# A change to a kernel

A Trainium2 kernel in raw Bass. Each change is traced through the code before it is run; then its result is given, and at the end why.

## The inputs

The reference program's inputs, by name, type and shape:

~~~text
L0_attn_x: float32 [1, 2048, 128]
L0_attn_Wq: float32 [128, 1024]
L0_attn_Wk: float32 [128, 1024]
L0_attn_Wv: float32 [128, 1024]
L0_attn_Wo: float32 [1024, 128]
L0_attn_W_feat: float32 [64, 128]
L0_ffn_Wr1: float32 [128, 32]
L0_ffn_br1: float32 [32]
L0_ffn_Wr2: float32 [32, 8]
L0_ffn_br2: float32 [8]
L0_ffn_Ws1: float32 [128, 512]
L0_ffn_bs1: float32 [512]
L0_ffn_Ws2: float32 [512, 128]
L0_ffn_bs2: float32 [128]
L0_ffn_We1: float32 [8, 128, 512]
L0_ffn_be1: float32 [8, 512]
L0_ffn_We2: float32 [8, 512, 128]
L0_ffn_be2: float32 [8, 128]
~~~

## The kernel

This version passes the check below. Parts that the changes do not touch are left out, as marked.

~~~python
from contextlib import ExitStack
import concourse.bass as bass
import concourse.mybir as mybir
# ... lines 4 to 9 stand in the diff
P = 128
HD = 64
NF = 128
HG = 4
NCHUNK = 16
UNIT = 4
TU = UNIT * P
EV = HD + 1
LN_EPS = 1e-5
EPS = 1e-6
def build(nc, x, Wq, Wk, Wv, Wo, W_feat, Wr1, br1, Wr2, br2, Ws1, bs1, Ws2, bs2, We1, be1, We2, be2, out):
    T, C = x.shape[1], x.shape[2]
    H = Wq.shape[1] // HD
    NG = H // HG
    GW = HG * HD
    NU = NCHUNK // UNIT
# ... lines 26 to 35 stand in the diff
        def sem(name):
            return ctx.enter_context(nc.semaphore(name))
        x_sb = sb("x_sb", [P, NCHUNK, C])
        xn = sb("xn", [P, NCHUNK, C])
        xT_hi = sb("xT_hi", [P, T], F32R)
        xT_lo = sb("xT_lo", [P, T], F32R)
        ident = sb("ident", [P, P])
# ... lines 43 to 46 left out
        w_raw = sb("w_raw", [P, 3, GW])
        w_hi = sb("w_hi", [P, 3, GW], F32R)
# ... lines 49 to 71 stand in the diff
        top = sb("top", [P, NCHUNK, 8])
        top_at = sb("top_at", [P, NCHUNK, 8], U32)
        top_e = sb("top_e", [P, NCHUNK, 2])
# ... lines 75 to 92 stand in the diff
        w_in = [sem("wq_in"), sem("wk_in"), sem("wv_in")]
        wo_in, wf_in = sem("wo_in"), sem("wf_in")
        r_in, b_in, e2_in, bd_in = sem("r_in"), sem("b_in"), sem("e2_in"), sem("bd_in")
        e1_in = [sem("e1_in0"), sem("e1_in1")]
        out_done = sem("out_done")
        consts_done = sem("consts_done")
        bd_zero = sem("bd_zero")
        half_done = sem("half_done")
        eps_done, rstd_done = sem("eps_done"), sem("rstd_done")
        r_split = sem("r_split")
        w_hi_done = [sem("wq_hi_done"), sem("wk_hi_done"), sem("wv_hi_done")]
        w_split = [sem("wq_split"), sem("wk_split"), sem("wv_split")]
        hi_done = sem("hi_done")
        e1_split = sem("e1_split")
# ... lines 107 to 111 left out
        w_done, wt_ready, wt_done = sem("w_done"), sem("wt_ready"), sem("wt_done")
        proj_ready, q_copied, q_squared = sem("proj_ready"), sem("q_copied"), sem("q_squared")
        feat_ready, phi_done = sem("feat_ready"), sem("phi_done")
        score_ready, masked = sem("score_ready"), sem("masked")
# ... lines 116 to 144 stand in the diff
                sp.dma_start(x_sb[:, u * UNIT:(u + 1) * UNIT, :], x_d[:, u * UNIT:(u + 1) * UNIT, :]).then_inc(x_in[u], 16)
            for j, (src, arrived) in enumerate(((Wq, w_in[0]), (Wk, w_in[1]), (Wv, w_in[2]))):
                sp.dma_start(w_raw[:, j, :], src[:, 0:GW]).then_inc(arrived, 16)
            sp.wait_ge(bd_zero, 1)
            sp.dma_start(wr1[:, 0:R], Wr1).then_inc(r_in, 16)
# ... lines 150 to 171 stand in the diff
            for u in range(NU):
                sp.wait_ge(res_done, u + 1)
                sp.dma_start(out_d[:, u * UNIT:(u + 1) * UNIT, :], x_sb[:, u * UNIT:(u + 1) * UNIT, :]).then_inc(out_done, 16)
            sp.wait_ge(out_done, 16 * NU)
        @block.gpsimd
        def _(pool):
            nc.gpsimd.memset(ident[:, :], 0.0).then_inc(consts_done, 1)
            nc.gpsimd.memset(minus_half[:, :], -0.5)
# ... lines 180 to 193 stand in the diff
            nc.gpsimd.tensor_tensor(rstd[:, :], rstd[:, :], minus_half[:, :], ALU.pow).then_inc(rstd_done, 1)
            splits = [0]
            def split(hi, lo, raw):
                nc.gpsimd.tensor_copy(hi, raw).then_inc(hi_done, 1)
                splits[0] += 1
# ... lines 199 to 211 stand in the diff
                nc.tensor.matmul(dst, l_hi, r_hi, start=start, stop=False)
                nc.tensor.matmul(dst, l_hi, r_lo, start=False, stop=False)
                return nc.tensor.matmul(dst, l_lo, r_hi, start=False, stop=stop)
            pe.wait_ge(consts_done, 2)
            for u in range(NU):
                pe.wait_ge(xn_done, u + 1)
                for c in range(UNIT):
                    last = nc.tensor.transpose(bank[u][:, c * P:(c + 1) * P], xn[:, u * UNIT + c, :], ident[:, :])
                last.then_inc(xt_ready, 1)
            pe.wait_ge(r_split, 1)
# ... lines 222 to 228 stand in the diff
                    pe.wait_ge(rh_done, n // UNIT + 1)
                last = nc.tensor.matmul(bank[0][:, n * E:(n + 1) * E],
# ... lines 231 to 237 stand in the diff
                if attends:
                    if c == 0:
                        pe.wait_ge(phi_done, n * 2 + 2 * UNIT)
                    for h in range(HG):
# ... lines 242 to 249 left out
                def feature(h):
                    j = n + FEAT_AHEAD
                    s = (i + FEAT_AHEAD) % 2
                    if h == 0:
                        pe.wait_ge(q_squared, j + 1)
                    if not isinstance(j, int) or j > 0:
# ... lines 256 to 262 stand in the diff
                if attends and i > 0:
                    pe.wait_ge(st_done, g * (NCHUNK - 1) + i)
# ... lines 265 to 271 stand in the diff
                        pe.wait_ge(xlo_done, NU)
                    if b == 0 and t0 == 0:
                        pe.wait_ge(w_split[0], g + (i + PROJ_AHEAD) // NCHUNK + 1)
# ... lines 275 to 281 left out
                if attends:
                    pe.wait_ge(masked, n + 1)
                    if c == 0:
                        pe.wait_ge(v_done, n + UNIT)
                    for h in range(HG):
# ... lines 287 to 293 stand in the diff
                    for h in range(HG):
                        last = nc.tensor.matmul(STATE[:, h * EV:(h + 1) * EV], k_tok[:, h, :], v1[:, u, c, h, :],
                                                start=True, stop=True)
                    if i == 0:
# ... lines 298 to 304 stand in the diff
                    if i > -FEAT_AHEAD:
                        pe.wait_ge(v_done, n + FEAT_AHEAD)
                    last = mm3(VY[:, 0:GW], xT_hi[:, j * P:(j + 1) * P], xT_lo[:, j * P:(j + 1) * P],
                               w_hi[:, 2, :], w_lo[:, 2, :])
# ... lines 309 to 315 left out
            def output(g, i, dst):
                pe.wait_ge(yt_done, g * NCHUNK + (i + 1))
                for p in range(2):
                    last = nc.tensor.matmul(dst[:, 384:384 + C], yT[:, p, :], wo[:, bass.ds(g * 2 + p, 1), :],
                                            start=(p == 0), stop=(p == 1))
# ... lines 321 to 367 stand in the diff
                act.wait_ge(xt_ready, u + 1)
                nc.scalar.copy(xT_hi[:, u * TU:(u + 1) * TU], bank[u][:, :]).then_inc(xhi_done, 1)
            for j in range(3):
                act.wait_ge(w_in[j], 16)
                nc.scalar.copy(w_hi[:, j, :], w_raw[:, j, :]).then_inc(w_hi_done[j], 1)
            act.wait_ge(r_in, 64)
            for u in range(NU):
# ... lines 375 to 381 stand in the diff
                    act.wait_ge(w_in[j], g * 16 + 32)
                    act.wait_ge(vy_ready if j == 2 else proj_ready, g * NCHUNK + slots)
                    nc.scalar.copy(w_hi[:, j, :], w_raw[:, j, :]).then_inc(w_hi_done[j], 1)
                if 0 <= i < NCHUNK - 1:
                    act.wait_ge(ktok_ready, g * (NCHUNK - 1) + (i + 1))
                    nc.scalar.copy(k_tok[:, :, :], KTOK[:, :]).then_inc(ktok_done, 1)
                def features(h):
# ... lines 389 to 402 stand in the diff
                        act.wait_ge(yt_ready, n + 1)
                    if i == -FEAT_AHEAD:
                        act.wait_ge(consts_done, 5)
                    nc.scalar.copy(v1[:, (i + FEAT_AHEAD) // UNIT % 2, i % UNIT, :, 0:HD],
                                   VY[:, 0:GW].rearrange("p (h d) -> p h d", d=HD)).then_inc(v_done, 1)
                if i >= 0:
                    act.wait_ge(yt_ready, n + 1)
                    nc.scalar.copy(yT[:, :, :], VY[:, GW:2 * GW]).then_inc(yt_done, 1)
            def after(g):
                pass
            def between(i):
                if i == 2:
                    act.wait_ge(lgs_done, 1)
                    nc.scalar.activation(gate[:, :, :], gate[:, :, :], ACT.Exp).then_inc(ex_done, 1)
# ... lines 417 to 436 stand in the diff
            def link(ins):
                chain[0] += 1
                ins.then_inc(dve, 1)
                vec.wait_ge(dve, chain[0])
# ... lines 441 to 463 left out
            for j in range(3):
                vec.wait_ge(w_hi_done[j], 1)
                nc.vector.tensor_tensor(w_lo[:, j, :], w_raw[:, j, :], w_hi[:, j, :].bitcast(F32),
# ... lines 467 to 473 stand in the diff
                    vec.wait_ge(w_hi_done[j], g + 2)
                    nc.vector.tensor_tensor(w_lo[:, j, :], w_raw[:, j, :], w_hi[:, j, :].bitcast(F32),
                                            ALU.subtract).then_inc(w_split[j], 1)
# ... lines 477 to 484 stand in the diff
                    nc.vector.tensor_copy(stack[HD:P, s, 1, :], PROJ[HD:P, :]).then_inc(q_copied, 1)
                if i >= 0:
                    vec.wait_ge(outp_ready, n + 1)
# ... lines 488 to 507 left out
            def after(g):
                vec.wait_ge(st_ready, g * (NCHUNK + 1) + (NCHUNK + 1))
                gather(NCHUNK - 1, OUT)
            def bc(a, k=E):
                return a.unsqueeze(2).to_broadcast([P, NCHUNK, k])
            def between(i):
                if i == 1:
                    vec.wait_ge(lg_done, 1)
                    link(nc.vector.tensor_reduce(row1[:, :], gate[:, :, :], AX.X, ALU.max))
                    nc.vector.tensor_tensor(gate[:, :, :], gate[:, :, :], bc(row1[:, :]), ALU.subtract).then_inc(lgs_done, 1)
                if i == 3:
                    vec.wait_ge(ex_done, 1)
                    link(nc.vector.tensor_reduce(row1[:, :], gate[:, :, :], AX.X, ALU.add))
                    link(nc.vector.reciprocal(row1[:, :], row1[:, :]))
                    link(nc.vector.tensor_tensor(gate[:, :, :], gate[:, :, :], bc(row1[:, :]), ALU.mult))
                    for n in range(NCHUNK):
                        last = nc.vector.max(top[:, n, :], gate[:, n, :])
                    link(last)
                    nc.vector.tensor_tensor(row2[:, :], top[:, :, 1], top[:, :, 0], ALU.subtract).then_inc(d_done, 1)
                if i == 4:
                    for n in range(NCHUNK):
                        last = nc.vector.max_index(top_at[:, n, :], top[:, n, :], gate[:, n, :])
                    link(last)
                    link(nc.vector.tensor_copy(top_e[:, :, :], top_at[:, :, 0:2]))
                if i == 6:
# ... lines 533 to 568 stand in the diff
def kernel(**inputs):
# ... lines 570 to 577 left out
        args.append(nc.dram_tensor(name, a.shape, mybir.dt.from_np(a.dtype), kind="ExternalInput").ap())
    shape = arrays['L0_attn_x'].shape
# ... lines 580 to 582 left out
~~~

## The check

Each version is built for the chip and then run in the instruction-level simulator with its race detector on. The run must end, and the outputs must be finite and agree with the reference within bounds. A version can fail by a data race, a semaphore race, a deadlock, NaN or inf, wrong values, a read of memory that it has not written, or a refusal by the build. The simulator fills memory that was never written with NaN and refuses most reads of bytes that still belong to an earlier tile.

## Change 1, to the kernel above

~~~diff
--- before.py
+++ after.py
@@ -4,6 +4,7 @@
 F32 = mybir.dt.float32
 F32R = mybir.dt.float32r
 U32 = mybir.dt.uint32
+I32 = mybir.dt.int32
 ALU = mybir.AluOpType
 ACT = mybir.ActivationFunctionType
 AX = mybir.AxisListType
@@ -26,10 +27,15 @@
     R = Wr1.shape[1]
     E, _, I = We1.shape
     IB = I // P
-    NX = E + 1
-    assert T == NCHUNK * P and C == P and W_feat.shape == (HD, NF)
+    TOP = 2
+    TILES = TOP * NCHUNK + E - 1
+    SHIFT = P.bit_length() - 1
+    RING = 3
+    assert TILES % RING == 0 and T == NCHUNK * P and C == P and W_feat.shape == (HD, NF)
     x_d = x.rearrange("a (n p) c -> p (a n) c", p=P)
     out_d = out.rearrange("a (n p) c -> p (a n) c", p=P)
+    x_slots = nc.dram_tensor("x_slots", (TILES * P, C), F32, kind="Internal").ap()
+    y_slots = nc.dram_tensor("y_slots", (TILES * P, C), F32, kind="Internal").ap()
     with ExitStack() as ctx:
         def sb(name, shape, dt=F32):
             return ctx.enter_context(nc.sbuf_tensor(name, shape, dt))
@@ -49,23 +55,35 @@
         w_lo = sb("w_lo", [P, 3, GW], F32R)
         wo = sb("wo", [P, H * HD // P, C])
         wf_q = sb("wf_q", [P, 2, NF])
-        stack = sb("stack", [P, 2, 2, TU])
-        phi = sb("phi", [P, 2, 2, HG, TU])
+        area = sb("area", [P, 5 * HG * TU])
+        phi = area[:, 0:4 * HG * TU].rearrange("p (u a h t) -> p u a h t", u=2, a=2, h=HG)
+        stack = area[:, 4 * HG * TU:].rearrange("p (s h t) -> p s h t", s=2, h=2)
+        hr = area[0:R + 1, 0:T]
+        x_tiles = area[:, 0:TILES * C].rearrange("p (n c) -> p n c", c=C)
+        y_tiles = area[:, TILES * C:2 * TILES * C].rearrange("p (n c) -> p n c", c=C)
+        hid = area[:, TILES * C:TILES * C + 2 * I * UNIT].rearrange("p (s b t) -> p s b t", s=2, b=IB)
         v1 = sb("v1", [P, 2, UNIT, HG, EV])
-        causal = sb("causal", [P, HG, P])
-        probs = sb("probs", [P, HG, P])
-        k_tok = sb("k_tok", [P, HG, NF])
-        state = sb("state", [P, 2, HG, EV])
+        causal = sb("causal", [P, P])
         den = sb("den", [P, HG])
-        y = sb("y", [P, HG, HD])
-        yT = sb("yT", [P, 2, P])
+        places, used = {}, 0
+        for name, size in (("probs", HG * P), ("k_tok", HG * NF), ("state", 2 * HG * EV), ("y", HG * HD), ("yT", 2 * P)):
+            places[name] = slice(used, used + size)
+            used += size
+        small = sb("small", [P, used])
+        probs = small[:, places["probs"]].rearrange("p (h q) -> p h q", h=HG)
+        k_tok = small[:, places["k_tok"]].rearrange("p (h f) -> p h f", h=HG)
+        state = small[:, places["state"]].rearrange("p (s h e) -> p s h e", s=2, h=HG)
+        y = small[:, places["y"]].rearrange("p (h d) -> p h d", h=HG)
+        yT = small[:, places["yT"]].rearrange("p (b t) -> p b t", b=2)
+        h_tile = small[:, 0:RING * I].rearrange("p (s i) -> p s i", s=RING)
+        hT_tile = small[:, RING * I:(RING + 1) * I].rearrange("p (b t) -> p b t", b=IB)
         s_sum = sb("s_sum", [P, NCHUNK, C])
         wr1 = sb("wr1", [P, P])
-        wr1_hi = sb("wr1_hi", [P, P], F32R)
-        wr1_lo = sb("wr1_lo", [P, P], F32R)
+        xg_hi = sb("xg_hi", [P, RING, P], F32R)
+        xg_lo = sb("xg_lo", [P, RING, P], F32R)
+        wr1_hi, wr1_lo = xg_hi[:, 0, :], xg_lo[:, 0, :]
         br1_c = sb("br1_c", [R, 1])
         wr2 = sb("wr2", [R + 1, E])
-        hr = sb("hr", [R + 1, T])
         gate = sb("gate", [P, NCHUNK, E])
         row1 = sb("row1", [P, NCHUNK])
         row2 = sb("row2", [P, NCHUNK])
@@ -75,18 +93,34 @@
         tp = sb("tp", [P, 2, NCHUNK])
         iota_e = sb("iota_e", [P, NCHUNK, E])
         wtok = sb("wtok", [P, NCHUNK, E])
+        chosen = sb("chosen", [P, TOP, NCHUNK, E])
         wtmp = sb("wtmp", [P, NCHUNK, E])
+        before = sb("before", [P, P])
+        ones = sb("ones", [P, P])
+        ranks = sb("ranks", [P, 2, NCHUNK, E])
+        upto = sb("upto", [P, NCHUNK, E])
+        count_i = sb("count_i", [P, E], I32)
+        tiles_of = sb("tiles_of", [P, E])
+        tile_end = sb("tile_end", [P, E])
+        slot_base = sb("slot_base", [P, E])
+        slot_f = sb("slot_f", [P, TOP, NCHUNK])
+        slot = sb("slot", [P, TOP, NCHUNK], U32)
+        iota_t = sb("iota_t", [P, TILES, E - 1])
+        expert_f = sb("expert_f", [P, TILES])
+        expert = sb("expert", [P, TILES], I32)
         wtokT = sb("wtokT", [P, P])
         be2_bd = sb("be2_bd", [P, NCHUNK, C])
         bs2_b = sb("bs2_b", [P, C])
         e1_raw = sb("e1_raw", [P, 2, I])
-        e1_hi = sb("e1_hi", [P, NX, I], F32R)
-        e1_lo = sb("e1_lo", [P, NX, I], F32R)
-        e1_rows = sb("e1_rows", [P, P])
-        e1_b = sb("e1_b", [P, NX, IB])
-        e2 = sb("e2", [P, NX, IB, C])
-        hid = [phi[:, k // 2, k % 2, :, :] for k in range(3)]
+        e1_hi = sb("e1_hi", [P, E + 1, I], F32R)
+        e1_lo = sb("e1_lo", [P, E + 1, I], F32R)
+        s1_rows = sb("s1_rows", [P, P])
+        s1_b = sb("s1_b", [P, IB])
+        e1_b = sb("e1_b", [P, E, I])
+        e2 = sb("e2", [P, E + 1, IB, C])
         acc = xn
+        x_ring = e1_raw[:, 0, 0:RING * C].rearrange("p (s c) -> p s c", c=C)
+        got = e1_raw[:, :, :].rearrange("p a (b k c) -> p (a b) k c", b=2, k=TOP)
         bank = [ctx.enter_context(nc.psum_tensor(f"bank{i}", [P, 512], F32)) for i in range(8)]
         PROJ, VY, FEAT, SCORE, KTOK, OUT, STATE = bank[0], bank[1], bank[2:4], bank[4], bank[5], bank[6], bank[7]
         x_in = [sem(f"x_in{i}") for i in range(NU)]
@@ -116,29 +150,57 @@
         ktok_ready, ktok_done = sem("ktok_ready"), sem("ktok_done")
         outp_ready, y_done = sem("outp_ready"), sem("y_done")
         vy_ready, v_done, yt_ready, yt_done = sem("vy_ready"), sem("v_done"), sem("yt_ready"), sem("yt_done")
-        den_done, m_done, lgs_done = sem("den_done"), sem("m_done"), sem("lgs_done")
+        den_done, lgs_done = sem("den_done"), sem("lgs_done")
         st_ready, st_done, s_added = sem("st_ready"), sem("st_done"), sem("s_added")
+        chosen_done, rank_ready, rank_done, slots_done = sem("chosen_done"), sem("rank_ready"), sem("rank_done"), sem("slots_done")
+        experts_done, scattered, zeroed = sem("experts_done"), sem("scattered"), sem("zeroed")
+        xg_in = [sem(f"xg_in{i}") for i in range(RING)]
         h_ready, h_done = sem("h_ready"), sem("h_done")
         o_ready, o_done = sem("o_ready"), sem("o_done")
-        g_done, res_done = sem("g_done"), sem("res_done")
+        t_placed, t_ready, t_hi, t_lo = sem("t_placed"), sem("t_ready"), sem("t_hi"), sem("t_lo")
+        l1_ready, l1_biased, l1_done = sem("l1_ready"), sem("l1_biased"), sem("l1_done")
+        ht_ready, ht_done = sem("ht_ready"), sem("ht_done")
+        l2_ready, l2_done = sem("l2_ready"), sem("l2_done")
+        stored, gathered, combined = sem("stored"), [sem(f"gathered{i}") for i in range(4)], sem("combined")
+        g_done, m_done, res_done = sem("g_done"), sem("m_done"), sem("res_done")
         block = ctx.enter_context(nc.Block())
-        LAST = NG * NCHUNK
         FEAT_AHEAD, PROJ_AHEAD = 4, 5
-        def over_groups(eng, step, after, between=None):
-            for n in range(-PROJ_AHEAD, 0):
-                step(0, n)
-            with eng.Fori(0, NG - 1) as g:
+        def group_0(step, after, between):
+            for i in range(-PROJ_AHEAD, NCHUNK):
+                step(0, i, NCHUNK)
+                if i >= 0:
+                    between(i)
+            after(0)
+        def other_groups(eng, step, after, between):
+            end = NG * NCHUNK
+            for i in range(-PROJ_AHEAD, 0):
+                step(1, i, end)
+            with eng.Fori(1, NG - 1) as g:
                 for i in range(NCHUNK):
-                    step(g, i)
+                    step(g, i, end)
                 after(g)
             for i in range(NCHUNK):
-                step(NG - 1, i)
-                if between is not None:
-                    between(i)
+                step(NG - 1, i, end)
+                between(i)
             after(NG - 1)
-        def ahead(g, i, by):
-            return i + by >= 0 and not (isinstance(g, int) and g * NCHUNK + i + by >= LAST)
+        def ahead(g, i, by, end):
+            return i + by >= 0 and not (isinstance(g, int) and g * NCHUNK + i + by >= end)
+        def nothing(i):
+            pass
+        L1_AHEAD, X_AHEAD = 2, 3
+        def over_tiles(eng, turn):
+            for s in range(-X_AHEAD, 0):
+                turn(s, s % RING)
+            with eng.Fori(0, TILES // RING - 1) as r:
+                for k in range(RING):
+                    turn(r * RING + k, k)
+            for k in range(RING):
+                turn(TILES - RING + k, k)
+        def within(s, by):
+            return not isinstance(s, int) or 0 <= s + by < TILES
         RESPLIT = {9: (0, 14), 11: (1, 16), 12: (2, 16)}
+        GATE_STEP = 12
+        ZERO_DMAS = -(-TILES // NCHUNK)
         @block.sync
         def _(sp):
             for u in range(NU):
@@ -150,22 +212,36 @@
             sp.dma_start(br1_c[:, :], br1.rearrange("(r a) -> r a", a=1)).then_inc(r_in, 16)
             sp.dma_start(wr2[0:R, :], Wr2).then_inc(r_in, 16)
             sp.dma_start(wr2[R:R + 1, :], br2.rearrange("(a e) -> a e", a=1)).then_inc(r_in, 16)
-            sp.dma_start(e1_rows[0:IB, :], bs1.rearrange("(b p) -> b p", p=P)).then_inc(b_in, 16)
-            sp.dma_start(e1_rows[IB:NX * IB, :], be1.rearrange("e (b p) -> (e b) p", p=P)).then_inc(b_in, 16)
             sp.dma_start(wf_q[0:HD, 0, :], W_feat).then_inc(wf_in, 16)
             sp.dma_start(wf_q[HD:P, 1, :], W_feat).then_inc(wf_in, 16)
             sp.dma_start(wo[:, :, :], Wo.rearrange("(b p) c -> p b c", p=P)).then_inc(wo_in, 16)
-            for e in range(NX):
+            for j, src in enumerate((Wq, Wk, Wv)):
+                sp.wait_ge(w_split[j], 1)
+                sp.dma_start(w_raw[:, j, :], src[:, GW:2 * GW]).then_inc(w_in[j], 16)
+            sp.wait_ge(bd_zero, 2)
+            slots_by_row = x_slots.rearrange("(p n) c -> p n c", p=P)
+            for n in range(0, TILES, NCHUNK):
+                w = min(NCHUNK, TILES - n)
+                sp.dma_start(slots_by_row[:, n:n + w, :], be2_bd[:, 0:w, :]).then_inc(zeroed, 16)
+            for e in range(E + 1):
                 if e >= 2:
                     sp.wait_ge(e1_split, e - 1)
-                sp.dma_start(e1_raw[:, e % 2, :], Ws1 if e == 0 else We1[e - 1]).then_inc(e1_in[e % 2], 16)
+                sp.dma_start(e1_raw[:, e % 2, :], Ws1 if e == E else We1[e]).then_inc(e1_in[e % 2], 16)
+            sp.dma_start(s1_rows[0:IB, :], bs1.rearrange("(b p) -> b p", p=P)).then_inc(b_in, 16)
             sp.dma_start(bs2_b[:, :], bs2.rearrange("(a c) -> a c", a=1).broadcast_to([P, C])).then_inc(b_in, 16)
-            sp.dma_start(e2[:, 0, :, :], Ws2.rearrange("(b p) c -> p b c", p=P)).then_inc(e2_in, 16)
-            sp.dma_start(e2[:, 1:NX, :, :], We2.rearrange("e (b p) c -> p e b c", p=P)).then_inc(e2_in, 16)
-            sp.wait_ge(bd_zero, 2)
+            sp.dma_start(e1_b[:, :, :], be1.rearrange("(a e) i -> a e i", a=1).broadcast_to([P, E, I])).then_inc(b_in, 16)
+            sp.dma_start(e2[:, 0:E, :, :], We2.rearrange("e (b p) c -> p e b c", p=P)).then_inc(e2_in, 16)
+            sp.dma_start(e2[:, E, :, :], Ws2.rearrange("(b p) c -> p b c", p=P)).then_inc(e2_in, 16)
+            sp.wait_ge(zeroed, 16 * ZERO_DMAS)
             for n in range(NCHUNK):
                 sp.dma_start(be2_bd[n * E:(n + 1) * E, n, :], be2).then_inc(bd_in, 16)
-            with sp.Fori(0, NG - 1) as g:
+            sp.wait_ge(scattered, 16 * TOP * NCHUNK)
+            sp.wait_ge(s_added, NCHUNK)
+            per = TILES // RING
+            for m in range(RING):
+                sp.dma_start(x_tiles[:, m * per:(m + 1) * per, :],
+                             x_slots[m * per * P:(m + 1) * per * P, :].rearrange("(n p) c -> p n c", p=P)).then_inc(xg_in[m], 16)
+            with sp.Fori(1, NG - 1) as g:
                 for j, src in enumerate((Wq, Wk, Wv)):
                     sp.wait_ge(w_split[j], g + 1)
                     sp.dma_start(w_raw[:, j, :], src[:, bass.ds((g + 1) * GW, GW)]).then_inc(w_in[j], 16)
@@ -180,14 +256,20 @@
             pool.wait_ge(consts_done, 1)
             nc.gpsimd.affine_select(out=ident[:, :], in_=ident[:, :], compare_op=ALU.not_equal, fill=1.0, base=0,
                                     pattern=[[-1, P]], channel_multiplier=1).then_inc(consts_done, 1)
-            nc.gpsimd.memset(e1_rows[:, :], 0.0)
+            nc.gpsimd.memset(s1_rows[:, :], 0.0)
             nc.gpsimd.memset(wr1[:, :], 0.0).then_inc(bd_zero, 1)
+            nc.gpsimd.memset(ones[:, :], 1.0)
+            nc.gpsimd.memset(before[:, :], 1.0)
+            nc.gpsimd.iota(iota_t[:, :, :], pattern=[[1, TILES], [0, E - 1]], base=0, channel_multiplier=0,
+                           allow_small_or_imprecise_dtypes=True)
             nc.gpsimd.iota(iota_e[:, :, :], pattern=[[0, NCHUNK], [1, E]], base=0, channel_multiplier=0,
                            allow_small_or_imprecise_dtypes=True)
-            nc.gpsimd.memset(causal[:, :, :], 1.0).then_inc(consts_done, 1)
+            nc.gpsimd.memset(causal[:, :], 1.0).then_inc(consts_done, 1)
             pool.wait_ge(consts_done, 3)
-            nc.gpsimd.affine_select(out=causal[:, :, :], in_=causal[:, :, :], compare_op=ALU.is_ge, fill=0.0, base=0,
-                                    pattern=[[0, HG], [1, P]], channel_multiplier=-1).then_inc(consts_done, 1)
+            nc.gpsimd.affine_select(out=causal[:, :], in_=causal[:, :], compare_op=ALU.is_ge, fill=0.0, base=0,
+                                    pattern=[[1, P]], channel_multiplier=-1)
+            nc.gpsimd.affine_select(out=before[:, :], in_=before[:, :], compare_op=ALU.is_gt, fill=0.0, base=0,
+                                    pattern=[[1, P]], channel_multiplier=-1).then_inc(consts_done, 1)
             pool.wait_ge(var_done, 1)
             nc.gpsimd.tensor_scalar(rstd[:, :], mean_var[:, :, 1], LN_EPS, None, ALU.add).then_inc(eps_done, 1)
             pool.wait_ge(eps_done, 1)
@@ -199,13 +281,31 @@
                 pool.wait_ge(hi_done, splits[0])
                 return nc.gpsimd.tensor_tensor(lo, raw, hi.bitcast(F32), ALU.subtract)
             pool.wait_ge(r_in, 64)
-            split(wr1_hi[:, :], wr1_lo[:, :], wr1[:, :]).then_inc(r_split, 1)
+            split(wr1_hi, wr1_lo, wr1[:, :]).then_inc(r_split, 1)
             nc.gpsimd.memset(v1[:, :, :, :, :], 1.0).then_inc(consts_done, 1)
             nc.gpsimd.memset(s_sum[:, :, :], 0.0).then_inc(consts_done, 1)
             nc.gpsimd.memset(be2_bd[:, :, :], 0.0).then_inc(bd_zero, 1)
-            for e in range(NX):
+            for e in range(E + 1):
                 pool.wait_ge(e1_in[e % 2], 16 * (e // 2 + 1))
                 split(e1_hi[:, e, :], e1_lo[:, e, :], e1_raw[:, e % 2, :]).then_inc(e1_split, 1)
+            pool.wait_ge(slots_done, 1)
+            pool.wait_ge(zeroed, 16 * ZERO_DMAS)
+            for n in range(NCHUNK):
+                for k in range(TOP):
+                    nc.gpsimd.indirect_dma_start(x_slots, bass.IndirectOffsetOnAxis(ap=slot[:, k, n:n + 1], axis=0),
+                                                 xn[:, n, :], None).then_inc(scattered, 16)
+            by_tile = y_slots.rearrange("(n p) c -> p n c", p=P)
+            with pool.Fori(0, TILES // RING) as r:
+                pool.wait_ge(l2_done, r * RING + RING)
+                at = bass.ds(r * RING, RING)
+                nc.gpsimd.dma_start(by_tile[:, at, :], y_tiles[:, at, :]).then_inc(stored, 16)
+            pool.wait_ge(stored, 16 * (TILES // RING))
+            for n in range(NCHUNK):
+                if n >= 4:
+                    pool.wait_ge(combined, n - 3)
+                for k in range(TOP):
+                    nc.gpsimd.indirect_dma_start(got[:, n % 4, k, :], None, y_slots,
+                                                 bass.IndirectOffsetOnAxis(ap=slot[:, k, n:n + 1], axis=0)).then_inc(gathered[n % 4], 16)
         @block.tensor
         def _(pe):
             def mm3(dst, l_hi, l_lo, r_hi, r_lo, start=True, stop=True):
@@ -222,7 +322,7 @@
             pe.wait_ge(half_done, 1)
             for u in range(NU):
                 pe.wait_ge(xlo_done, u + 1)
-                mm3(bank[4 + u][:, :], wr1_hi[:, :], wr1_lo[:, :], xT_hi[:, u * TU:(u + 1) * TU],
+                mm3(bank[4 + u][:, :], wr1_hi, wr1_lo, xT_hi[:, u * TU:(u + 1) * TU],
                     xT_lo[:, u * TU:(u + 1) * TU]).then_inc(rh_ready, 1)
             for n in range(NCHUNK):
                 if n % UNIT == 0:
@@ -231,7 +331,7 @@
                                         hr[:, n * P:(n + 1) * P], wr2[:, :], start=True, stop=True)
             last.then_inc(lg_ready, 1)
             pe.wait_ge(lg_done, 1)
-            def step(g, i):
+            def step(g, i, end):
                 n = g * NCHUNK + i
                 u, c = (i // UNIT) % 2, i % UNIT
                 attends = i >= 0
@@ -256,7 +356,7 @@
                         pe.wait_ge(phi_done, j * 2 + (h - 1))
                     nc.tensor.matmul(FEAT[h][:, :], wf_q[:, h, :], stack[:, s, h, :],
                                      start=True, stop=True).then_inc(feat_ready, 1)
-                if ahead(g, i, FEAT_AHEAD):
+                if ahead(g, i, FEAT_AHEAD, end):
                     if i == -FEAT_AHEAD:
                         pe.wait_ge(wf_in, 32)
                     feature(0)
@@ -265,7 +365,7 @@
                     for h in range(HG):
                         nc.tensor.matmul(OUT[:, h * EV:(h + 1) * EV], phi[:, u, 0, h, c * P:(c + 1) * P],
                                          state[:, i % 2, h, :], start=(h == 0), stop=False, skip_group_check=True)
-                if ahead(g, i, PROJ_AHEAD):
+                if ahead(g, i, PROJ_AHEAD, end):
                     b = (i + PROJ_AHEAD) % UNIT
                     t0 = (i + PROJ_AHEAD) % NCHUNK // UNIT * TU
                     if i == -PROJ_AHEAD:
@@ -287,7 +387,7 @@
                         last = nc.tensor.matmul(OUT[:, h * EV:(h + 1) * EV], probs[:, h, :], v1[:, u, c, h, :],
                                                 start=(i == 0 and h == 0), stop=True, skip_group_check=True)
                     last.then_inc(outp_ready, 1)
-                if ahead(g, i, FEAT_AHEAD):
+                if ahead(g, i, FEAT_AHEAD, end):
                     feature(1)
                 if attends and i < NCHUNK - 1:
                     pe.wait_ge(ktok_done, g * (NCHUNK - 1) + (i + 1))
@@ -298,7 +398,7 @@
                         last.then_inc(st_ready, 1)
                 if attends and i > 0:
                     output(g, i - 1, STATE)
-                if ahead(g, i, FEAT_AHEAD):
+                if ahead(g, i, FEAT_AHEAD, end):
                     j = (i + FEAT_AHEAD) % NCHUNK
                     if j == 0:
                         pe.wait_ge(w_split[2], g + (i + FEAT_AHEAD) // NCHUNK + 1)
@@ -321,47 +421,75 @@
                 last.then_inc(st_ready, 1)
             def after(g):
                 output(g, NCHUNK - 1, OUT)
+            def between(i):
+                if i == 9:
+                    pe.wait_ge(chosen_done, 1)
+                    nc.tensor.matmul(KTOK[:, 0:P], before[:, :], wtmp[:, :, :], start=True, stop=True)
+                    nc.tensor.matmul(KTOK[:, P:2 * P], ones[:, :], wtmp[:, :, :], start=True,
+                                     stop=True).then_inc(rank_ready, 1)
+                    pe.wait_ge(rank_done, 1)
             pe.wait_ge(wo_in, 16)
-            over_groups(pe, step, after)
+            group_0(step, after, between)
+            pe.wait_ge(s_added, NCHUNK)
             pe.wait_ge(w_done, 1)
             pe.wait_ge(b_in, 48)
             nc.tensor.transpose(bank[0][:, 0:P], wtok[:, :, :], ident[:, :])
-            nc.tensor.transpose(bank[0][:, P:2 * P], e1_rows[:, :], ident[:, :]).then_inc(wt_ready, 1)
+            nc.tensor.transpose(bank[0][:, P:2 * P], s1_rows[:, :], ident[:, :]).then_inc(wt_ready, 1)
             pe.wait_ge(wt_done, 1)
-            pe.wait_ge(e1_split, NX)
+            pe.wait_ge(e1_split, E + 1)
             pe.wait_ge(e2_in, 32)
             pe.wait_ge(bd_in, 16 * NCHUNK)
-            with pe.Fori(0, NU) as u:
-                tokens = bass.ds(u * TU, TU)
-                def first(e):
+            def shared_first(u):
+                for b in range(IB):
+                    if u > 0:
+                        pe.wait_ge(h_done, (u - 1) * IB + b + 1)
+                    cols = slice(b * P, (b + 1) * P)
+                    t = slice(u * TU, (u + 1) * TU)
+                    mm3(bank[b][:, :], e1_hi[:, E, cols], e1_lo[:, E, cols], xT_hi[:, t], xT_lo[:, t]).then_inc(h_ready, 1)
+            shared_first(0)
+            for u in range(NU):
+                if u + 1 < NU:
+                    shared_first(u + 1)
+                pe.wait_ge(h_done, (u + 1) * IB)
+                if u >= 2:
+                    pe.wait_ge(o_done, u - 1)
+                dst = bank[4 + u % 2]
+                nc.tensor.matmul(dst[:, :], wtokT[:, :], be2_bd[:, u * UNIT:(u + 1) * UNIT, :], start=True,
+                                 stop=False, skip_group_check=True)
+                for c in range(UNIT):
                     for b in range(IB):
-                        if e > 0:
-                            pe.wait_ge(h_done, u * (NX * IB) + ((e - 1) * IB + b + 1))
-                        cols = slice(b * P, (b + 1) * P)
-                        mm3(bank[b][:, :], e1_hi[:, e, cols], e1_lo[:, e, cols], xT_hi[:, tokens],
-                            xT_lo[:, tokens]).then_inc(h_ready, 1)
-                def second(e):
-                    pe.wait_ge(h_done, u * (NX * IB) + (e + 1) * IB)
-                    if e in (1, 2):
-                        pe.wait_ge(o_done, u * NX + 1)
-                    elif e > 2:
-                        pe.wait_ge(o_done, u * NX + (e - 2))
-                    dst = bank[4 + e % 3]
-                    if e == 0:
-                        nc.tensor.matmul(dst[:, :], wtokT[:, :], be2_bd[:, bass.ds(u * UNIT, UNIT), :],
-                                         start=True, stop=False, skip_group_check=True)
-                    for c in range(UNIT):
-                        for b in range(IB):
-                            last = nc.tensor.matmul(dst[:, c * P:(c + 1) * P], hid[e % 3][:, b, c * P:(c + 1) * P],
-                                                    e2[:, e, b, :], start=(e > 0 and b == 0), stop=(b == IB - 1),
-                                                    skip_group_check=True)
-                    last.then_inc(o_ready, 1)
-                first(0)
-                for e in range(1, NX):
-                    first(e)
-                    second(e - 1)
-                second(NX - 1)
-                pe.wait_ge(o_done, u * NX + (NX - 1))
+                        last = nc.tensor.matmul(dst[:, c * P:(c + 1) * P], hid[:, u % 2, b, c * P:(c + 1) * P],
+                                                e2[:, E, b, :], start=False, stop=(b == IB - 1), skip_group_check=True)
+                last.then_inc(o_ready, 1)
+            pe.wait_ge(o_done, NU)
+            pe.wait_ge(experts_done, 1)
+            def turn(s, k):
+                if within(s, 0):
+                    pe.wait_ge(l1_done, s + 1)
+                    for b in range(IB):
+                        last = nc.tensor.transpose(bank[4][:, b * P:(b + 1) * P], h_tile[:, k, b * P:(b + 1) * P], ident[:, :])
+                    last.then_inc(ht_ready, 1)
+                if within(s, L1_AHEAD):
+                    kk = (k + L1_AHEAD) % RING
+                    of = nc.tensor.value_load(expert[0:1, bass.ds(s + L1_AHEAD, 1)], min_val=0, max_val=E - 1)
+                    pe.wait_ge(t_lo, s + (L1_AHEAD + 1))
+                    mm3(bank[kk][:, :], xg_hi[:, kk, :], xg_lo[:, kk, :], e1_hi[:, bass.ds(of, 1), :],
+                        e1_lo[:, bass.ds(of, 1), :]).then_inc(l1_ready, 1)
+                if within(s, X_AHEAD):
+                    if isinstance(s, int) and -X_AHEAD < s < 0:
+                        pe.wait_ge(t_lo, s + X_AHEAD)
+                    pe.wait_ge(t_placed, s + (X_AHEAD + 1))
+                    nc.tensor.transpose(bank[3][:, 0:P], x_ring[:, k, :], ident[:, :]).then_inc(t_ready, 1)
+                if within(s, 0):
+                    of = nc.tensor.value_load(expert[0:1, bass.ds(s, 1)], min_val=0, max_val=E - 1)
+                    pe.wait_ge(ht_done, s + 1)
+                    for b in range(IB):
+                        last = nc.tensor.matmul(bank[5 + k][:, 0:C], hT_tile[:, b, :], e2[:, bass.ds(of, 1), b, :],
+                                                start=(b == 0), stop=(b == IB - 1))
+                    last.then_inc(l2_ready, 1)
+            over_tiles(pe, turn)
+            pe.wait_ge(l2_done, TILES)
+            other_groups(pe, step, after, nothing)
         @block.scalar
         def _(act):
             for u in range(NU):
@@ -375,7 +503,7 @@
                 act.wait_ge(rh_ready, u + 1)
                 nc.scalar.activation(hr[0:R, u * TU:(u + 1) * TU], bank[4 + u][0:R, :], ACT.Relu,
                                      bias=br1_c[:, :]).then_inc(rh_done, 1)
-            def step(g, i):
+            def step(g, i, end):
                 n = g * NCHUNK + i
                 if i in RESPLIT and not isinstance(g, int):
                     j, slots = RESPLIT[i]
@@ -389,14 +517,14 @@
                     b, u = i % UNIT, (i + FEAT_AHEAD) // UNIT % 2
                     act.wait_ge(feat_ready, n * 2 + (2 * FEAT_AHEAD + h + 1))
                     nc.scalar.activation(phi[:, u, b // 2, b % 2 * 2 + h, :], FEAT[h][:, :], ACT.Exp).then_inc(phi_done, 1)
-                if ahead(g, i, FEAT_AHEAD):
+                if ahead(g, i, FEAT_AHEAD, end):
                     features(0)
-                if ahead(g, i, PROJ_AHEAD):
+                if ahead(g, i, PROJ_AHEAD, end):
                     s = (i + PROJ_AHEAD) % 2
                     act.wait_ge(q_copied, n + PROJ_AHEAD + 1)
                     nc.scalar.activation(stack[HD:P, s, 0, :], stack[0:HD, s, 0, :], ACT.Square)
                     nc.scalar.activation(stack[0:HD, s, 1, :], stack[HD:P, s, 1, :], ACT.Square).then_inc(q_squared, 1)
-                if ahead(g, i, FEAT_AHEAD):
+                if ahead(g, i, FEAT_AHEAD, end):
                     features(1)
                     act.wait_ge(vy_ready, n + FEAT_AHEAD + 1)
                     if i >= 0:
@@ -417,20 +545,38 @@
                 if i == 5:
                     act.wait_ge(d_done, 1)
                     nc.scalar.activation(row2[:, :], row2[:, :], ACT.Exp, scale=0.5).then_inc(e2x_done, 1)
-            over_groups(act, step, after, between)
+            group_0(step, after, between)
+            act.wait_ge(proj_ready, NCHUNK)
+            act.wait_ge(vy_ready, NCHUNK)
+            for j in range(3):
+                act.wait_ge(w_in[j], 32)
+                nc.scalar.copy(w_hi[:, j, :], w_raw[:, j, :]).then_inc(w_hi_done[j], 1)
             act.wait_ge(wt_ready, 1)
             nc.scalar.copy(wtokT[:, :], bank[0][:, 0:P])
-            nc.scalar.copy(e1_b[:, :, :], bank[0][:, P:P + NX * IB]).then_inc(wt_done, 1)
+            nc.scalar.copy(s1_b[:, :], bank[0][:, P:P + IB]).then_inc(wt_done, 1)
             act.wait_ge(wt_done, 1)
-            with act.Fori(0, NU) as u:
-                for e in range(NX):
-                    for b in range(IB):
-                        act.wait_ge(h_ready, u * (NX * IB) + (e * IB + b + 1))
-                        nc.scalar.activation(hid[e % 3][:, b, :], bank[b][:, :], ACT.Silu,
-                                             bias=e1_b[:, e, b:b + 1]).then_inc(h_done, 1)
-                act.wait_ge(o_done, u * NX + NX)
-                part = acc[:, bass.ds(u * UNIT, UNIT), :]
-                nc.scalar.activation(part, part, ACT.Silu).then_inc(g_done, 1)
+            for u in range(NU):
+                for b in range(IB):
+                    act.wait_ge(h_ready, u * IB + b + 1)
+                    nc.scalar.activation(hid[:, u % 2, b, :], bank[b][:, :], ACT.Silu,
+                                         bias=s1_b[:, b:b + 1]).then_inc(h_done, 1)
+            def turn(s, k):
+                if within(s, 0):
+                    act.wait_ge(ht_ready, s + 1)
+                    nc.scalar.copy(hT_tile[:, :, :], bank[4][:, :]).then_inc(ht_done, 1)
+                if within(s, L1_AHEAD):
+                    kk = (k + L1_AHEAD) % RING
+                    act.wait_ge(l1_biased, s + (L1_AHEAD + 1))
+                    nc.scalar.activation(h_tile[:, kk, :], h_tile[:, kk, :], ACT.Silu).then_inc(l1_done, 1)
+                if within(s, X_AHEAD):
+                    act.wait_ge(t_ready, s + (X_AHEAD + 1))
+                    nc.scalar.copy(xg_hi[:, k, :], bank[3][:, 0:P]).then_inc(t_hi, 1)
+            over_tiles(act, turn)
+            def gate_steps(i):
+                if i == GATE_STEP:
+                    act.wait_ge(combined, NCHUNK)
+                    nc.scalar.activation(acc[:, :, :], acc[:, :, :], ACT.Silu).then_inc(g_done, 1)
+            other_groups(act, step, after, gate_steps)
         @block.vector
         def _(vec):
             chain = [0]
@@ -467,7 +613,7 @@
                                         ALU.subtract).then_inc(w_split[j], 1)
             vec.wait_ge(lg_ready, 1)
             nc.vector.tensor_copy(gate[:, :, :], bank[0][:, 0:NCHUNK * E]).then_inc(lg_done, 1)
-            def step(g, i):
+            def step(g, i, end):
                 n = g * NCHUNK + i
                 if i in RESPLIT and not isinstance(g, int):
                     j = RESPLIT[i][0]
@@ -477,8 +623,8 @@
                 if i >= 0:
                     vec.wait_ge(score_ready, n + 1)
                     nc.vector.tensor_tensor(probs[:, :, :], SCORE[:, :].rearrange("p (h q) -> p h q", q=P),
-                                            causal[:, :, :], ALU.mult).then_inc(masked, 1)
-                if ahead(g, i, PROJ_AHEAD):
+                                            causal[:, :].unsqueeze(1).to_broadcast([P, HG, P]), ALU.mult).then_inc(masked, 1)
+                if ahead(g, i, PROJ_AHEAD, end):
                     s = (i + PROJ_AHEAD) % 2
                     vec.wait_ge(proj_ready, n + PROJ_AHEAD + 1)
                     nc.vector.tensor_copy(stack[0:HD, s, 0, :], PROJ[0:HD, :])
@@ -533,36 +679,94 @@
                     vec.wait_ge(e2x_done, 1)
                     link(nc.vector.tensor_scalar(row1[:, :], row2[:, :], 1.0, None, ALU.add))
                     link(nc.vector.reciprocal(tp[:, 0, :], row1[:, :]))
-                    link(nc.vector.tensor_tensor(tp[:, 1, :], tp[:, 0, :], row2[:, :], ALU.mult))
-                    link(nc.vector.tensor_tensor(wtok[:, :, :], iota_e[:, :, :], bc(top_e[:, :, 0]), ALU.is_equal))
-                    link(nc.vector.tensor_tensor(wtok[:, :, :], wtok[:, :, :], bc(tp[:, 0, :]), ALU.mult))
-                    link(nc.vector.tensor_tensor(wtmp[:, :, :], iota_e[:, :, :], bc(top_e[:, :, 1]), ALU.is_equal))
-                    link(nc.vector.tensor_tensor(wtmp[:, :, :], wtmp[:, :, :], bc(tp[:, 1, :]), ALU.mult))
-                    nc.vector.tensor_tensor(wtok[:, :, :], wtok[:, :, :], wtmp[:, :, :], ALU.add).then_inc(w_done, 1)
+                    nc.vector.tensor_tensor(tp[:, 1, :], tp[:, 0, :], row2[:, :], ALU.mult)
+                    for k in range(TOP):
+                        last = nc.vector.tensor_tensor(chosen[:, k, :, :], iota_e[:, :, :], bc(top_e[:, :, k]), ALU.is_equal)
+                    link(last)
+                    nc.vector.tensor_tensor(wtmp[:, :, :], chosen[:, 0, :, :], chosen[:, 1, :, :], ALU.add).then_inc(chosen_done, 1)
+                if i == 9:
+                    vec.wait_ge(rank_ready, 1)
+                    nc.vector.tensor_copy(ranks[:, :, :, :], KTOK[:, 0:2 * P]).then_inc(rank_done, 1)
+                    vec.wait_ge(rank_done, 1)
+                    for e in range(E):
+                        last = nc.vector.tensor_tensor_scan(upto[:, :, e], ones[:, 0:NCHUNK], ranks[:, 1, :, e], 0.0,
+                                                            ALU.mult, ALU.add)
+                    link(last)
+                    link(nc.vector.tensor_scalar(count_i[:, :], upto[:, NCHUNK - 1, :], float(P - 1), None, ALU.add))
+                    link(nc.vector.tensor_scalar(count_i[:, :], count_i[:, :], SHIFT, None, ALU.arith_shift_right))
+                    link(nc.vector.tensor_copy(tiles_of[:, :], count_i[:, :]))
+                    link(nc.vector.tensor_tensor_scan(tile_end[:, :], ones[:, 0:E], tiles_of[:, :], 0.0, ALU.mult, ALU.add))
+                    link(nc.vector.tensor_tensor(slot_base[:, :], tile_end[:, :], tiles_of[:, :], ALU.subtract))
+                    link(nc.vector.tensor_scalar(slot_base[:, :], slot_base[:, :], float(P), None, ALU.mult))
+                    link(nc.vector.tensor_tensor(upto[:, :, :], upto[:, :, :], ranks[:, 1, :, :], ALU.subtract))
+                    link(nc.vector.tensor_tensor(upto[:, :, :], upto[:, :, :], ranks[:, 0, :, :], ALU.add))
+                    link(nc.vector.tensor_tensor(upto[:, :, :], upto[:, :, :],
+                                                 slot_base[:, :].unsqueeze(1).to_broadcast([P, NCHUNK, E]), ALU.add))
+                    for k in range(TOP):
+                        link(nc.vector.tensor_tensor(wtmp[:, :, :], upto[:, :, :], chosen[:, k, :, :], ALU.mult))
+                        link(nc.vector.tensor_reduce(slot_f[:, k, :], wtmp[:, :, :], AX.X, ALU.add))
+                    nc.vector.tensor_copy(slot[:, :, :], slot_f[:, :, :]).then_inc(slots_done, 1)
+                if i == 10:
+                    link(nc.vector.tensor_tensor(iota_t[:, :, :], iota_t[:, :, :],
+                                                 tile_end[:, 0:E - 1].unsqueeze(1).to_broadcast([P, TILES, E - 1]), ALU.is_ge))
+                    link(nc.vector.tensor_reduce(expert_f[:, :], iota_t[:, :, :], AX.X, ALU.add))
+                    nc.vector.tensor_copy(expert[:, :], expert_f[:, :]).then_inc(experts_done, 1)
+                    for k in range(TOP):
+                        last = nc.vector.tensor_tensor(chosen[:, k, :, :], chosen[:, k, :, :], bc(tp[:, k, :]), ALU.mult)
+                    link(last)
+                    nc.vector.tensor_tensor(wtok[:, :, :], chosen[:, 0, :, :], chosen[:, 1, :, :], ALU.add).then_inc(w_done, 1)
             vec.wait_ge(consts_done, 6)
-            over_groups(vec, step, after, between)
+            group_0(step, after, between)
+            for j in range(3):
+                vec.wait_ge(w_hi_done[j], 2)
+                nc.vector.tensor_tensor(w_lo[:, j, :], w_raw[:, j, :], w_hi[:, j, :].bitcast(F32),
+                                        ALU.subtract).then_inc(w_split[j], 1)
             vec.wait_ge(b_in, 48)
-            vec.wait_ge(w_done, 1)
-            with vec.Fori(0, NU) as u:
-                part = bass.ds(u * UNIT, UNIT)
-                for e in range(NX):
-                    vec.wait_ge(o_ready, u * NX + (e + 1))
-                    src = bank[4 + e % 3]
-                    if e == 0:
-                        nc.vector.tensor_tensor(acc[:, part, :], src[:, :].rearrange("p (n c) -> p n c", c=C),
-                                                bs2_b[:, :].unsqueeze(1).to_broadcast([P, UNIT, C]),
-                                                ALU.add).then_inc(o_done, 1)
-                    else:
-                        vec.wait_ge(o_done, u * NX + e)
-                        for c in range(UNIT):
-                            at = bass.ds(u * UNIT + c, 1)
-                            last = nc.vector.scalar_tensor_tensor(acc[:, at, :], src[:, c * P:(c + 1) * P],
-                                                                  wtok[:, at, e - 1], acc[:, at, :], ALU.mult, ALU.add)
-                        last.then_inc(o_done, 1)
-                vec.wait_ge(g_done, u + 1)
+            vec.wait_ge(scattered, 16 * TOP * NCHUNK)
+            for u in range(NU):
+                vec.wait_ge(o_ready, u + 1)
+                nc.vector.tensor_tensor(acc[:, u * UNIT:(u + 1) * UNIT, :],
+                                        bank[4 + u % 2][:, :].rearrange("p (n c) -> p n c", c=C),
+                                        bs2_b[:, :].unsqueeze(1).to_broadcast([P, UNIT, C]), ALU.add).then_inc(o_done, 1)
+            vec.wait_ge(experts_done, 1)
+            for m in range(RING):
+                vec.wait_ge(xg_in[m], 16)
+            def turn(s, k):
+                if within(s, X_AHEAD):
+                    nc.vector.tensor_copy(x_ring[:, k, :], x_tiles[:, bass.ds(s + X_AHEAD, 1), :]).then_inc(t_placed, 1)
+                if within(s, L1_AHEAD):
+                    kk = (k + L1_AHEAD) % RING
+                    of = nc.vector.value_load(expert[0:1, bass.ds(s + L1_AHEAD, 1)], min_val=0, max_val=E - 1)
+                    vec.wait_ge(l1_ready, s + (L1_AHEAD + 1))
+                    nc.vector.tensor_tensor(h_tile[:, kk, :], bank[kk][:, :], e1_b[:, bass.ds(of, 1), :], ALU.add).then_inc(l1_biased, 1)
+                if within(s, X_AHEAD):
+                    vec.wait_ge(t_hi, s + (X_AHEAD + 1))
+                    nc.vector.tensor_tensor(xg_lo[:, k, :], bank[3][:, 0:P], xg_hi[:, k, :].bitcast(F32),
+                                            ALU.subtract).then_inc(t_lo, 1)
+                if within(s, 0):
+                    vec.wait_ge(l2_ready, s + 1)
+                    nc.vector.tensor_copy(y_tiles[:, bass.ds(s, 1), :], bank[5 + k][:, 0:C]).then_inc(l2_done, 1)
+            over_tiles(vec, turn)
+            def finish(u):
+                part = slice(u * UNIT, (u + 1) * UNIT)
                 nc.vector.tensor_tensor(s_sum[:, part, :], s_sum[:, part, :], acc[:, part, :], ALU.mult).then_inc(m_done, 1)
                 vec.wait_ge(m_done, u + 1)
                 nc.vector.tensor_tensor(x_sb[:, part, :], x_sb[:, part, :], s_sum[:, part, :], ALU.add).then_inc(res_done, 1)
+            def combine(i):
+                if 1 <= i < 9:
+                    for n in (2 * i - 2, 2 * i - 1):
+                        vec.wait_ge(gathered[n % 4], 16 * TOP * (n // 4 + 1))
+                        link(nc.vector.scalar_tensor_tensor(acc[:, n, :], got[:, n % 4, 0, :], tp[:, 0, n:n + 1],
+                                                            acc[:, n, :], ALU.mult, ALU.add))
+                        nc.vector.scalar_tensor_tensor(acc[:, n, :], got[:, n % 4, 1, :], tp[:, 1, n:n + 1],
+                                                       acc[:, n, :], ALU.mult, ALU.add).then_inc(combined, 1)
+                if i > GATE_STEP:
+                    if i == GATE_STEP + 1:
+                        vec.wait_ge(g_done, 1)
+                    finish(i - GATE_STEP - 1)
+            other_groups(vec, step, after, combine)
+            vec.wait_ge(s_added, NG * NCHUNK)
+            finish(NU - 1)
 NAMES = ['L0_attn_x', 'L0_attn_Wq', 'L0_attn_Wk', 'L0_attn_Wv', 'L0_attn_Wo', 'L0_attn_W_feat',
          'L0_ffn_Wr1', 'L0_ffn_br1', 'L0_ffn_Wr2', 'L0_ffn_br2', 'L0_ffn_Ws1', 'L0_ffn_bs1', 'L0_ffn_Ws2',
          'L0_ffn_bs2', 'L0_ffn_We1', 'L0_ffn_be1', 'L0_ffn_We2', 'L0_ffn_be2']
~~~

### Trace

1. The diff in order.
 - Constants: TOP=2, TILES=2·16+E−1, RING=3. `wtokT` [P,P] fixes NCHUNK·E=128, so E=8 and TILES=39. New DRAM buffers are `x_slots` and `y_slots`.
 - SBUF: `area` carries `phi`, `stack`, `hr`, `x_tiles`, `y_tiles` and `hid`. `small` carries `probs`, `k_tok`, `state`, `y`, `yT`, `h_tile` and `hT_tile`. `e1_raw` carries `x_ring` and `got`.
 - Semaphores: new ones for ranks, slots, scatter, tile pipeline, stores and gathers. `over_groups` is cut into `group_0` and `other_groups`, with `over_tiles` between.
 - SP: early weight reload, zeroing of `x_slots`, biases, then loads of `x_tiles`.
 - Pool: new constants, 32 scatters, 13 stores, 32 gathers.
 - PE, ACT, DVE: ranks in KTOK, shared expert, tile turns, then groups 1 and up, with the combine inside the last group.

2. Shapes. `hid` needs four blocks of 512 per slot, so I=512 and IB=4. `area` has 5·4·512=10240 floats. `phi` is 0..8191 and `stack` 8192..10239. `x_tiles` is 0..4991, `y_tiles` 4992..9983, `hid` 4992..9087. `small` has 512+512+520+256+256=2056 floats; `h_tile` and `hT_tile` take 2048. All views fit.

3. Space in bytes, for the printed tensors. x_sb, xn, xT_hi and xT_lo take 32768; ident 512; w_raw, w_hi and w_lo 9216; wf_q 1024; area 40960; v1 8320; causal and small 8736; s_sum 8192; wr1 and xg 3584. Router, rank and slot tensors take about 8900, and wtokT, be2_bd and bs2_b 9216. e1_raw, e1_hi and e1_lo take 40960; s1 528; e1_b 16384; e2 18432. With wo at 2048 the sum is about 209800, against about 208 KiB. A few small tensors are not printed, so the total cannot be closed exactly; H=16 adds 2048 and still leaves about 1 KiB. A refusal is possible but not shown.

4. Rank arithmetic. `before[p,q]` is 1 where q−p>0, so the first matmul counts earlier tokens in the chunk and `ones` gives chunk totals. Both write KTOK with start=True in disjoint columns; the Trainium skill's PSUM page says the flag clears bits, not data, so the first result stays. PE step 9 waits `ktok_done` 10, so ACT has left KTOK; `rank_done` guards its next write. Slots: 4096 assignments plus at most 8·127 of padding, over 128, give at most 39 tiles. Does `wtmp` change under PE? DVE waits `rank_ready` first. Closed.

5. Zero and scatter. ZERO_DMAS=3, for n=0, 16, 32. Both Pool and SP wait `zeroed` 48 before the scatters and before refilling `be2_bd`. The scatters read `xn`; DVE waits `scattered` 512 before writing `acc`, which is `xn`. Destination rows are unique by rank. SP waits `scattered` and `s_added` 16 before filling `x_tiles` over `phi`; the 16th sum follows PE's last reads of `phi`. Closed.

6. Weight counts. SP's early reload brings each `w_in` to 32, and ACT waits 32 after `group_0`. In the loop at g=1, SP waits `w_split` 2 and raises `w_in` to 48, matching `g * 16 + 32`; DVE waits `w_hi_done` 3. `b_in` still totals 48 and `e2_in` 32. Closed.

7. Shared expert. ACT for u=2 rewrites `hid` slot 0 after `h_ready` 9. PE issues that matmul after the second layer of u=0, and matmuls complete in order. Output banks 4 and 5 are guarded by `o_done, u - 1`. Closed.

8. Tile turns. Static turns −3, −2, −1; r=0..11 give s=0..35; then 36, 37, 38.
 - Bank kk: at turn s PE writes tile s+2, whose bank held tile s−1; `l1_done, s + 1` has passed. Closed.
 - Bank 3: tile s+3 is transposed after `t_lo` s+3, DVE's last read of tile s+2. Closed.
 - Bank 5+k: there is no direct wait on DVE's copy of tile s−3. At a middle turn, `t_lo` s+3 comes from DVE turn s−1, behind that copy on a strict FIFO queue. At s=38 the copy of tile 35 (DVE turn 35) precedes `l1_biased` 39 (turn 36), which leads to `l1_done` 39. Closed.
 - `hT_tile`: ACT waits `ht_ready` s+1, behind PE's layer 2 of s−1. Closed.

9. `x_ring` and `got` on `e1_raw`. PE's `e1_split` 9 precedes `o_ready`, which DVE awaits before its first `x_ring` write. The gathers come after `stored` 208, hence after `l2_done` 39 and every transpose. Each `got` slot waits `combined, n - 3`. Closed.

10. Leaving the tile phase. Pool runs `pool.wait_ge(l2_done, r * RING + RING)` and then `nc.gpsimd.dma_start(by_tile[:, at, :], y_tiles[:, at, :]).then_inc(stored, 16)`. For r=12 this starts after `l2_done` 39 and reads tiles 36..38, area columns 9600..9983.
 PE runs `pe.wait_ge(l2_done, TILES)`, the same value 39, and then `other_groups`. At i=−5 it projects for stack slot 0, at i=−4 for slot 1. DVE waits only `proj_ready` 17 and 18 before `nc.vector.tensor_copy(stack[0:HD, s, 0, :], PROJ[0:HD, :])`.
 Slot 1, h=0 is 8192+1024=9216..9727, which holds y tile 36 (9600..9727) and most of 33..35. Slot 1, h=1 is 9728..10239, holding tiles 37 and 38. Slot 0, h=0 is 8192..8703, tiles 25..28, read by stores r=8 and 9.

11. Does anything order the stores before these writes? `stored` is a new semaphore, so every use is in the diff: the increment and `pool.wait_ge(stored, 16 * (TILES // RING))` on Pool alone. The next signal from Pool to others is `gathered`, awaited by DVE in `combine` at i=1 of the last group, after the prelude has written both stack slots. SP's waits do not name `stored`. `l2_done` marks the copy into `y_tiles`, not the DMA read out of it. ACT has the same gap when its Square writes `stack` and its Exp writes `phi` u=1 (4096..8191, tiles 0..24).
 The Trainium skill's DMA page gives the completion semaphore as the ordering a kernel author has. That page puts a DMA's fixed cost near 2 µs, so the overlap may also be real in time for the last store.

12. Remaining places. `small` is reused by group 1 only after PE waits `l2_done` 39, which follows the last reads of `h_tile` and `hT_tile`. `finish` runs on i=13, 14, 15 for u=0..2, then u=3 after `s_added`. These close.

13. Weighing. The unordered pair is the store of `y_tiles` out of `area` against the DVE write of `stack` in the same bytes. It is missing on every schedule and met at the prelude of group 1, before any output is compared. Wrong values would be a consequence; the space margin is a lesser risk. The forecast is a data race.

Verdict before the run: it fails with a data race (chance of passing: 5 in 100).

### Result

The version failed with a data race.

~~~text
RaceCondition: Single-core race (core 0)
WRITE(area) without proper synchronization with prior op READ(area) that updates stored to 144, but this WRITE only waited on stored >= 0. The prior op is SDMA packets on SWDGE queue 0 (qPoolDynamic) engines 0,1,2,3,4,5,6,7,8,9,10,11,12,13,14,15 (#40 on engine 0).
Prior Instruction I-333 :  PL DMACopy out=[dt.float32@y_slots_set:R[Pool_tmp_323][[128, 128], [16384, 3], [1, 128]], R64[Pool_bcreg1_lo:Pool_bcreg1_hi]] in=[dt.float32@area_set:R[Pool_tmp_331][[10240, 128], [128, 3], [1, 128]], R64[Pool_bcreg1_lo:Pool_bcreg1_hi]] queue=qPoolDynamic mode=Copy oob_is_err=True cce_op=AluOpType.bypass single_packet=False ant_dge_precooked=False  update:S[stored]+=16
Current Instruction I-4906 : DVE TensorCopy wait:S[proj_ready]>=17 out=[dt.float32@area_set+8192:[[10240, 64], [1, 512]]] in=[dt.float32@bank0_set:[[512, 64], [1, 512]]] 
~~~

## Trying a fix

Steps 10 and 11 found this. `stored` 144 is the ninth store, r=8, reading y tiles 24..26; DVE's I-4906 writes `area` from column 8192 after only `proj_ready` 17. PE must hold that projection until `stored` 208, which also covers ACT's Square and Exp.

~~~diff
--- before.py
+++ after.py
@@ -490,4 +490,5 @@
             over_tiles(pe, turn)
             pe.wait_ge(l2_done, TILES)
+            pe.wait_ge(stored, 16 * (TILES // RING))
             other_groups(pe, step, after, nothing)
         @block.scalar
~~~

Every later write to `stack` or `phi` follows `proj_ready`, `q_copied` or `feat_ready`, all downstream of PE's new wait. The count is 16·13=208, the full total. Pool's stores need only `l2_done`, so no cycle of waits arises, and no space is added. The remaining risk is a second fault hidden behind the first, mainly in the last group's `finish`, whose guards against earlier `s_sum` additions rest on left-out lines. Chance of passing: 88 in 100.

The patched version passed the check.

The run confirms that the reported race is gone and no second fault showed; the patched version was not run on a chip. The patch cures the fault: later writes over the stored columns follow PE's wait. "PE must hold that projection" is too strong: a wait on DVE before its first `stack` write would also do. PE's first projections give up their overlap with the stores. The forecast's worry over `finish` was a guess at left-out lines.

## Why change 1 failed

`l2_done` says that DVE has filled `y_tiles`, not that the DMA has read them. In the kernel before the change `stack` was a tensor of its own and no DMA read it.

The rule comes from the Trainium skill's DMA page: a DMA is ordered by its full completion count. A chip could store overwritten rows; not run.

The trace in hindsight. The forecast was right. Steps 10 and 11 decided it: the overlay of `stack` on `y_tiles`, then the single wait on `stored`. Step 10 even listed the reported store, r=8, for slot 0.

Step 10 is false in one detail: "most of 33..35". Tiles 33 to 36 occupy 9216 to 9727, so slot 1, h=0 covers all four entirely.

Step 5's order through `s_added`, "the 16th sum follows PE's last reads of `phi`", rested on left-out lines. Step 3 left the space total open; the program was built and simulated, which settles it. The patched version supports the closings of steps 4 to 9 and 12 in the simulator only.

To carry over. When separate tensors are merged into one area, list every DMA that reads or writes the old view and check that every later write to an overlapping view is ordered after that DMA's reads and writes, for example by a wait, directly or through a chain, on its full completion count, and not only after the count that started it.
